# A change to a kernel

A Trainium2 kernel in raw Bass. Each change is traced through the code before it is run; then its result is given, and at the end why.

## The inputs

From the reference program:

~~~python
kernel_name = 'mk_xattn_seq_d1_seqx_r2_51e4e8'
~~~

The reference program's inputs, by name, type and shape:

~~~text
x: float32 [4, 2048, 640]
ctx_768: float32 [4, 154, 384]
L0_xattn_Wq: float32 [640, 640]
L0_xattn_Wk: float32 [384, 640]
L0_xattn_Wv: float32 [384, 640]
L0_xattn_Wq_ca: float32 [4, 640]
L0_xattn_Wk_ca: float32 [384, 640]
L0_xattn_Wv_ca: float32 [384, 640]
L0_xattn_Wout: float32 [640, 640]
L0_xattn_b_out: float32 [640]
~~~

## The kernel

This version passes the check below. Parts that the changes do not touch are left out, as marked.

~~~python
from contextlib import ExitStack
import numpy as np
import concourse.bass as bass
from concourse import mybir
F32 = mybir.dt.float32
F32R = mybir.dt.float32r
ACT = mybir.ActivationFunctionType
ALU = mybir.AluOpType
AX_X = mybir.AxisListType.X
B, S, HID = 4, 2048, 640
HEADS, DH = 8, 80
CAD, TOK, CTX = 384, 4, 154
KEYS = CTX - TOK
SCALE = float(DH) ** -0.5
P = 128
KT = HID // P
CT = CAD // P
CHUNK = 512
CHUNKS = S // CHUNK
ST = CHUNK // P
NST = S // P
VW = DH + 1
REM = KEYS - P
GRP = 4
KR = 120
VT = HEADS * KEYS // KR
VT_HALF = VT // 2
V_HEADS = [sorted({f // KEYS for f in (KR * n, KR * n + KR - 1)}) for n in range(VT_HALF)]
V_ORDER = [0, VT_HALF - 1, 3, 1, 2]
V_SHARED = [n for n in range(VT_HALF) if len(V_HEADS[n]) == 2]
ENC_W = max(KR * n % KEYS for n in range(VT_HALF)) + KR
HT = HEADS * TOK
HALF = HID // 2
BH = B * HT
ROW_OF = np.linspace(0, CAD - 1, S).astype(np.int64)
WIN0 = [int(ROW_OF[CHUNK * i]) for i in range(CHUNKS)]
WIN = max(int(ROW_OF[CHUNK * i + CHUNK - 1]) - WIN0[i] + 1 for i in range(CHUNKS))
TILE_HEADS = [[h for h in range(HEADS) if h * DH < (j + 1) * P and (h + 1) * DH > j * P] for j in range(KT)]
PAIRS = [(j, h) for j in range(KT) for h in TILE_HEADS[j]]
PAIR_AT = {jh: n for n, jh in enumerate(PAIRS)}
BANK_HEADS = [[0, 1, 2], [3, 4, 5], [6, 7]]
def score_runs():
    runs = []
    for bank, heads in enumerate(BANK_HEADS):
        for j in range(KT):
            own = [h for h in TILE_HEADS[j] if h in heads]
            if own:
                runs.append((bank, j, own[0], len(own)))
    return runs
RUNS = score_runs()
SLOTS = S // P
# ... lines 52 to 64 left out
                order.append(("gather", c + 1))
        order += [("o", s, 0), ("o", s, 1)]
    used, copied, use, bank = [0, 0], [0, 0], {}, 1
    for name in order:
        bank = name[2] if name[0] == "o" else 1 - bank
        use[name] = (bank, used[bank], copied[bank])
        used[bank] += 1
        copied[bank] += name[0] != "o"
    return use, used, copied
X_AT = [[0, 1], [2], [3, 4], []]
GATHER_AT = 2
T_USE, T_USED, T_COPIED = turns()
T_HIGH = {}
for _use in T_USE:
    if _use[0] == "q":
        T_HIGH[_use] = len(T_HIGH)
T_HIGHS = len(T_HIGH)
START = 1
GX = CHUNKS * KT
XC_LOADS = 4
XC_AT = [3, 3, 4, 4]
XT_RING = 9
XT_STORES = [sum(m % XT_RING == n for m in range(KT, GX)) for n in range(XT_RING)]
XT_NTH = [sum(k % XT_RING == m % XT_RING for k in range(KT, m + 1)) for m in range(GX)]
Q0_MM = 3 * KT
RUNG = 16
DIFF = TOK - 1
YW = HEADS * DIFF
GYW = YW + TOK
SW = GYW + 1
PHASES, GROUPS = 2, 4
UNITS = CHUNKS * CT * GROUPS
M_BANKS = 3
T_BANK = 2
E_BUFS = 2
UNITS_EARLY = 6
def unit_order():
    early, late = [], []
    for q in range(CHUNKS):
        units = [(ct, r) for ct in range(CT) for r in range(GROUPS)]
        early += [(0, q, ct, r) for ct, r in units]
        n = UNITS_EARLY if q + 2 < CHUNKS else 0
        early += [(1, q, ct, r) for ct, r in units[:n]]
        late += [(1, q, ct, r) for ct, r in units[n:]]
    return early + late, len(early)
UNIT_ORDER, PHASE0_UNITS = unit_order()
AFTER_TURNED, AFTER_PRODUCTS, AFTER_QUERIES = range(3)
TRIPLES = {8: (AFTER_TURNED, AFTER_QUERIES), 9: (AFTER_PRODUCTS,), 10: (AFTER_TURNED,), 11: (AFTER_TURNED,), 12: (AFTER_TURNED,),
           13: (AFTER_TURNED, AFTER_QUERIES), 14: (AFTER_PRODUCTS,), 15: (AFTER_TURNED,), 16: (AFTER_TURNED,), 17: (AFTER_TURNED,),
           18: (AFTER_TURNED, AFTER_QUERIES), 19: (AFTER_PRODUCTS,), 20: (AFTER_TURNED,)}
UNITS_BEFORE_SPLIT = 12
Q0_FILL = [0] * 8 + [4, 4, 3, 2, 2, 3, 3, 3, 3, 3, 3, 3, 3]
Q0_ENDS = (12, 17)
Q0_SPLIT, Q0_TURNED, Q0_TRIPLE = 9, 3, 5
UNITS_STEP = 3
def turned_pieces():
    order = []
    for m in range(GX):
        order.append(("x", m))
        if m > KT and m % KT == 2:
            order.append(("g", m // KT - 1))
    return order + [("g", CHUNKS - 1)]
PIECES = turned_pieces()
E_W = GROUPS * CAD
def constants():
    ident = np.eye(P, dtype=np.float32)
    head_of = np.zeros((P, KT, HEADS), np.float32)
    for j in range(KT):
        for p in range(P):
            head_of[p, j, (j * P + p) // DH] = 1
    block_of = np.zeros((1, 1), np.float32)
    pick = np.zeros((CHUNKS, WIN, CHUNK), np.float32)
    for s in range(S):
        pick[s // CHUNK, ROW_OF[s] - WIN0[s // CHUNK], s % CHUNK] = 1
    rem_of = np.zeros((KR, len(V_SHARED), 2), np.float32)
    for m, n in enumerate(V_SHARED):
        for p in range(KR):
            rem_of[p, m, (KR * n + p) // KEYS - V_HEADS[n][0]] = 1
    last_row = np.zeros((1, 1), np.float32)
    hi_lo = np.eye(2, dtype=np.float32)
    spread = np.zeros((1, 1), np.float32)
    return {"spread": spread, "ident": ident, "head_of": head_of, "block_of": block_of, "pick": pick, "rem_of": rem_of,
            "last_row": last_row, "hi_lo": hi_lo}
class Steps:
    def __init__(self, eng, sem, rounds, per_round):
        self.eng, self.sem, self.base, self.per_round, self.n = eng, sem, rounds * per_round, per_round, 0
    def done(self, instruction):
        instruction.then_inc(self.sem, 1)
        self.n += 1
        self.eng.wait_ge(self.sem, self.base + self.n)
    def close(self):
        assert self.n == self.per_round, (self.n, self.per_round)
def cross_attention(nc, x, ctx, Wq, Wk, Wv, Wq_ca, Wk_ca, Wv_ca, Wout, b_out,
                    c_ident, c_head_of, c_block_of, c_pick, c_rem_of, c_last_row, c_hi_lo, c_spread, out):
    with ExitStack() as stack:
        def sb(name, shape, dt=F32):
            return stack.enter_context(nc.sbuf_tensor(name, shape, dt))
        def sem(name):
            return stack.enter_context(nc.semaphore(name))
        ident = sb("ident", [P, P])
        head_of = sb("head_of", [P, KT, HEADS])
        rem_of = sb("rem_of", [KR, len(V_SHARED), 2])
        hi_lo = sb("hi_lo", [P, 2])
        wq_h, wq_l = sb("wq_h", [P, KT, HID], F32R), sb("wq_l", [P, KT, HID], F32R)
        wo_h, wo_l = sb("wo_h", [P, KT, HID], F32R), sb("wo_l", [P, KT, HID], F32R)
        vw2_b = sb("vw2_b", [3 * HT + 2, HID], F32R)
        vw2_all = nc.dram_tensor("vw2_all", (3, B * HT, HID), F32, kind="Internal").ap()
        gyw_b = sb("gyw_b", [P, len(PAIRS), GYW])
        gyw_all = nc.dram_tensor("gyw_all", (B, P, len(PAIRS) * GYW), F32, kind="Internal").ap()
        xc = sb("xc", [P, 2 * ST, HID])
        xt_h, xt_l = sb("xt_h", [P, KT, CHUNK], F32R), sb("xt_l", [P, KT, CHUNK], F32R)
        xt_raw = xt_l[:, :, :].bitcast(F32)
        xt_all = nc.dram_tensor("xt_all", (B * CHUNKS, P, KT * CHUNK), F32, kind="Internal").ap()
# ... lines 178 to 198 left out
        pick_all = nc.dram_tensor("pick_all", (CHUNKS, WIN, CHUNK), F32, kind="Internal").ap()
# ... lines 200 to 239 left out
        ps_t = stack.enter_context(nc.psum_tensor("ps_t", [P, 2, 512], F32))
        ps_s = stack.enter_context(nc.psum_tensor("ps_s", [P, 3, 512], F32))
        ps_w = stack.enter_context(nc.psum_tensor("ps_w", [P, 3, 512], F32))
        ps_t_flat = ps_t[:, :, :].rearrange("p a b -> p (a b)")
        ps_s_flat = ps_s[:, :, :].rearrange("p a b -> p (a b)")
        ps_w_flat = ps_w[:, :, :].rearrange("p a b -> p (a b)")
        su_small_in, su_misc_in, su_ca_in, su_wq_in, su_wout_in = (
            sem("su_small_in"), sem("su_misc_in"), sem("su_ca_in"), sem("su_wq_in"), sem("su_wout_in"))
# ... lines 248 to 265 left out
        xt_in, xt_high, xt_ready = sem("xt_in"), sem("xt_high"), sem("xt_ready")
        gx_turned, xt_copied, gx_used, y_copied, g_split, gt_full, g_ready = (
            sem("gx_turned"), sem("xt_copied"), sem("gx_used"), sem("y_copied"), sem("g_split"), sem("gt_full"),
            sem("g_ready"))
        max_full, max_free, cst_max, ca_full, ca_ready = (
            sem("max_full"), sem("max_free"), sem("cst_max"), sem("ca_full"), sem("ca_ready"))
        q0_full, q0_high, q0_free = sem("q0_full"), sem("q0_high"), sem("q0_free")
        sc_full, w_ready, w_used, sums_full, ssum_ready, z_full, z_done = (
            sem("sc_full"), sem("w_ready"), sem("w_used"), sem("sums_full"), sem("ssum_ready"), sem("z_full"),
            sem("z_done"))
        s2_ready, e2_ready, p2_ready = sem("s2_ready"), sem("e2_ready"), sem("p2_ready")
        pick_in, pick_out = sem("pick_in"), sem("pick_out")
        vw2_out, vw2_in, t_high = sem("vw2_out"), sem("vw2_in"), sem("t_high")
        t_full, t_free = [sem("t_full0"), sem("t_full1")], [sem("t_free0"), sem("t_free1")]
# ... lines 280 to 286 left out
        KV_LOADS = 5
        block = stack.enter_context(nc.Block())
        def bank_of(use):
            return T_USE[use][0]
        def filled(b, use):
            return b * T_USED[T_USE[use][0]] + T_USE[use][1] + 1
        def before(b, use):
            return START + b * T_COPIED[T_USE[use][0]] + T_USE[use][2]
        def copied(b, use):
            return before(b, use) + 1
        piece_bank = {piece: ps_t[:, n % 2, :] for n, piece in enumerate(PIECES)}
        score_banks = [ps_w[:, 0:2, 0:CAD], ps_t[:, 0:2, 0:CAD]]
        q0_banks = [ps_w[:, 2, :], ps_w[:, 2, :], ps_w[:, 2, :], ps_w[:, 0, :], ps_w[:, 2, :]]
        sums = ps_w[:, 2, 0:CAD]
        z_banks = [ps_s[0:WIN, 0, :], ps_w[0:WIN, 0, :]]
        def gy(bank):
            return ps_w[:, bank, 0:2 * HEADS * GYW].rearrange("p (t h n) -> p t h n", t=2, h=HEADS)
        def v_psum(n):
            wide = 2 * len(V_HEADS[n]) * DH
            bank = {1: ps_w[:, 0, :], 2: ps_w[:, 1, :], 3: ps_s[:, 2, :]}.get(n, ps_t[:, 1, :])
            at = 2 * DH if n == VT_HALF - 1 else 0
            return bank[0:KR, at:at + wide].rearrange("p (r n) -> p r n", r=2)
        def unit(u):
            return (*UNIT_ORDER[u], ps_s[:, u % M_BANKS, :])
        @block.sync
        def _(sp):
# ... lines 313 to 319 left out
            for b in range(B):
                def load_x(i, k):
                    sp.dma_start(xc[:, k * ST:(k + 1) * ST, :],
                                 x_rows[bass.ds(b * CHUNKS + i, 1)].rearrange("a p t n -> p (a t) n")).then_inc(xc_in[k], 16)
# ... lines 324 to 362 left out
                def load_xt(c):
                    sp.dma_start(xt_raw.rearrange("p k s -> p (k s)"),
                                 xt_all[bass.ds(b * CHUNKS + c, 1)].rearrange("a p n -> p (a n)")).then_inc(xt_in, 16)
                def load_pick(c):
                    use = ("gather", c - 1)
                    sp.wait_ge(t_full[bank_of(use)], filled(b, use))
                    sp.dma_start(pick[:, :].bitcast(F32), pick_all[c]).then_inc(pick_in, 16)
                sp.wait_ge(vw2_out, 16 * 3)
                for r in range(3):
                    sp.dma_start(vw2_b[r * HT:(r + 1) * HT, :].bitcast(F32), vw2_all[r, bass.ds(b * HT, HT), :]).then_inc(vw2_in, 16)
                sp.wait_ge(pick_out, 16)
                sp.dma_start(pick[:, :].bitcast(F32), pick_all[0]).then_inc(pick_in, 16)
                for c in range(1, CHUNKS):
                    if c > 1:
# ... lines 377 to 391 left out
        def _(pe):
            def mm(out, lhs, rhs, start, stop):
                return nc.tensor.matmul(out, lhs, rhs, start=start, stop=stop, skip_group_check=True)
            def mm3(out, lhs_h, lhs_l, rhs_h, rhs_l, start, stop):
                mm(out, lhs_h, rhs_h, start, False)
                mm(out, lhs_h, rhs_l, False, False)
                return mm(out, lhs_l, rhs_h, False, stop)
            def turned(out, in_):
                k = in_.shape[0]
                return nc.tensor.transpose(out, in_, ident[0:k, 0:k])
            def turn_wq(dst, j):
                for k in range(KT):
                    last = turned(dst[:, k * P:(k + 1) * P], stage_w[:, k, j * P:(j + 1) * P])
                last.then_inc(wq_turned, 1)
            pe.wait_ge(su_small_in, 16 * (B + 2))
            for c in range(CT):
                turned(ps_s[:, 2, c * B * TOK:(c + 1) * B * TOK], ca_rows[:, c * P:(c + 1) * P])
            for k in range(KT):
                at = CT * B * TOK + k * TOK
                last = turned(ps_s[:, 2, at:at + TOK], wqca_in[:, k * P:(k + 1) * P])
            last.then_inc(su_turned, 1)
            pe.wait_ge(su_turned_ready, 1)
            pe.wait_ge(su_ca_in, 16 * 2)
            for c in range(CT):
                for r, (w, lo, hi) in enumerate(((wk, 0, CAD), (wv, 0, CAD), (wk, CAD, HID), (wv, CAD, HID))):
                    last = mm(ps_w[32 * r:32 * (r + 1), 2, 0:hi - lo], ca_t[:, c, :], w[:, c, lo:hi], c == 0, c == CT - 1)
            last.then_inc(kv2_full, 1)
            pe.wait_ge(su_wq_in, 16)
# ... lines 420 to 423 left out
            for j in range(CT):
                k = P if j + CT < KT else 2 * 32
                last = turned(ps_s[:, 2, j * P:j * P + k], kv2_rows[0:k, j * P:(j + 1) * P])
            last.then_inc(kv2_turned, 1)
            pe.wait_ge(wq_copied, 1)
# ... lines 429 to 433 left out
            for kt in range(KT):
                for j in range(KT):
                    last = mm(ps_s[:, kt // 4, kt % 4 * BH:(kt % 4 + 1) * BH], wq_t[j][:, kt * P:(kt + 1) * P], k2_bd[:, j, :],
                              j == 0 and kt % 4 == 0, j == KT - 1)
            last.then_inc(m2_full, 1)
            pe.wait_ge(su_wout_in, 16)
            pe.wait_ge(v2_ready, 1)
            for half in range(2):
                for j in range(KT):
                    last = mm(ps_t[:, half, 0:HALF], v2_bd[:, j, :], stage_w[:, j, half * HALF:(half + 1) * HALF], j == 0, j == KT - 1)
            last.then_inc(vw2_full, 1)
            pe.wait_ge(vw2_ready, 1)
            def turn_x(k, kt, bank, full):
                for t in range(ST):
                    last = turned(bank[:, t * P:(t + 1) * P], xc[:, k * ST + t, kt * P:(kt + 1) * P])
                last.then_inc(full, 1)
            for b in range(B):
# ... lines 451 to 455 left out
                for c in range(CT):
                    last = turned(ps_w[:, 2, c * TOK:(c + 1) * TOK], ca_rows4[:, c * P:(c + 1) * P])
                last.then_inc(enc_full, 1)
                pe.wait_ge(enc_ready, 2 * (b + 1))
                if b == 0:
                    pe.wait_ge(m2_taken, 1)
                for j in range(KT):
                    for c in range(CT):
                        last = mm(ps_s[:, j // 3, j % 3 * KEYS:(j % 3 + 1) * KEYS], wk[:, c, j * P:(j + 1) * P],
                                  enc_t[:, c, 0:KEYS], c == 0, c == CT - 1)
                last.then_inc(k_full, 1)
                pe.wait_ge(cst_base, b + 1)
                for a in range(PHASES):
                    for c in range(CT):
                        last = turned(ps_w[:, a, c * P:(c + 1) * P], cst[:, c, a, :])
                    last.then_inc(ca_base_full, 1)
                for n in V_ORDER:
                    if n == 1:
                        pe.wait_ge(ca_base_ready, PHASES * (b + 1))
                    at, lo, hi = KR * n % KEYS, V_HEADS[n][0] * DH, (V_HEADS[n][-1] + 1) * DH
                    for c in range(CT):
                        last = mm(v_psum(n), enc_t[:, c, at:at + KR], wv[:, c, :].rearrange("p (r n) -> p r n", r=2)[:, :, lo:hi],
                                  c == 0 and n < VT_HALF - 1, c == CT - 1)
                    last.then_inc(v_full, 1)
                def products(i, kt):
                    pe.wait_ge(xt_copied, b * GX + i * KT + kt + 1)
                    if kt == 0 and i == 0:
                        pe.wait_ge(vals_ready, VT_HALF * (b + 1))
                        if b:
                            pe.wait_ge(gyw_in, 16 * b)
                        else:
                            pe.wait_ge(gyw_first, 1)
                    if kt == 0 and i:
                        pe.wait_ge(y_copied, (b * CHUNKS + i) * 2)
                    h0, hs, n0 = TILE_HEADS[kt][0], len(TILE_HEADS[kt]), PAIR_AT[(kt, TILE_HEADS[kt][0])]
                    for t in range(ST):
                        at = t % 2 * HEADS * GYW + h0 * GYW
                        last = mm(ps_w[:, t // 2, at:at + hs * GYW], xt[:, (i * KT + kt) % XT_RING, t * P:(t + 1) * P],
                                  gyw_b[:, n0:n0 + hs, :].rearrange("p n k -> p (n k)"), kt == 0 and t % 2 == 0, kt == KT - 1)
                    last.then_inc(gx_used, 1)
                def piece_free(piece):
                    n = PIECES.index(piece)
                    if n >= 2:
                        kind, old = PIECES[n - 2]
                        if kind == "x":
                            pe.wait_ge(xt_copied, b * GX + old + 1)
                        else:
                            pe.wait_ge(g_ready, b * CHUNKS + old + 1)
                def turn_g(i):
                    pe.wait_ge(g_split, b * CHUNKS + i + 1)
                    piece_free(("g", i))
                    for t in range(ST):
                        last = turned(piece_bank[("g", i)][:, t * P:(t + 1) * P], gst[:, t, :, :].rearrange("p h k -> p (h k)"))
                    last.then_inc(gt_full, 1)
                def max_unit(u):
                    phase, q, ct, r, bank = unit(u)
                    if u >= M_BANKS:
                        pe.wait_ge(max_free, b * PHASES * UNITS + u - M_BANKS + 1)
                    else:
                        pe.wait_ge(keys_ready, b + 1)
                    if phase == 0 and ct == 0 and r == 0:
                        pe.wait_ge(g_ready, b * CHUNKS + q + 1)
                    if u % M_BANKS == T_BANK and PHASE0_UNITS <= u < PHASE0_UNITS + M_BANKS:
                        pe.wait_ge(ca_ready, b * PHASES + 1)
                    rows = slice(32 * r, 32 * r + RUNG * phase + 3 * TOK)
                    mm(bank, ca_mat[rows, phase, ct * P:(ct + 1) * P], g[rows, q * CHUNK:(q + 1) * CHUNK], True,
                       True).then_inc(max_full, 1)
                def max_units(first, n):
                    for u in range(first, first + n):
                        max_unit(u)
                def queries0(n, count):
                    for n in range(n, min(n + count, KT * Q0_MM)):
                        j, r = divmod(n, Q0_MM)
                        kt, part = divmod(r, 3)
                        if r == 0 and j > 2:
                            pe.wait_ge(y_copied, 2 * CHUNKS * (b + 1) + j - KT + 1)
                        elif r == 0 and j:
                            pe.wait_ge(q0_free, b * KT + j)
                        if j == 0 and part == 0:
                            pe.wait_ge(xt_ready, b * CHUNKS * KT + kt + 1)
                        cols = slice(j * P, (j + 1) * P)
                        last = mm(q0_banks[j], (wq_h, wq_h, wq_l)[part][:, kt, cols], (xt_h, xt_l, xt_h)[part][:, kt, :],
                                  r == 0, r == Q0_MM - 1)
                        if r == Q0_MM - 1:
                            last.then_inc(q0_full, 1)
                done, first = 0, 0
                for m in range(GX + 1):
                    if m < GX:
                        i, kt = divmod(m, KT)
                        if kt == 0:
                            pe.wait_ge(xc_in[i % 2], 16 * (b * XC_LOADS + i // 2 + 1))
                        if m == 1:
                            pe.wait_ge(vals_ready, VT_HALF * b + 2)
                        piece_free(("x", m))
                        turn_x(i % 2, kt, piece_bank[("x", m)], gx_turned)
                    def triple(place):
                        nonlocal first
                        if place in TRIPLES.get(m, ()):
                            max_units(first, M_BANKS)
                            first += M_BANKS
                    if m in Q0_ENDS:
                        queries0(done, Q0_FILL[m])
                    triple(AFTER_TURNED)
                    if m >= 1:
                        i, kt = divmod(m - 1, KT)
                        products(i, kt)
                        if i and kt == 1:
                            turn_g(i - 1)
                    triple(AFTER_PRODUCTS)
                    if m not in Q0_ENDS:
                        queries0(done, Q0_FILL[m])
                    done += Q0_FILL[m]
                    triple(AFTER_QUERIES)
                queries0(done, Q0_SPLIT)
                turn_g(CHUNKS - 1)
                done += Q0_SPLIT
                queries0(done, Q0_TURNED)
                done += Q0_TURNED
                for u in range(first, PHASE0_UNITS, M_BANKS):
                    max_units(u, M_BANKS)
                    if u + M_BANKS < PHASE0_UNITS:
                        queries0(done, Q0_TRIPLE)
                        done += Q0_TRIPLE
                def turn_ca(a):
                    pe.wait_ge(cst_max, b * PHASES + a + 1)
                    for c in range(CT):
                        last = turned(ps_s[:, T_BANK, c * P:(c + 1) * P], cst[:, c, a, :])
                    last.then_inc(ca_full, 1)
                def scores(a, st):
                    if st == 0:
                        pe.wait_ge(ca_ready, b * PHASES + a + 1)
                        if a == 0:
                            pe.wait_ge(q0_free, b * KT + 4)
                            pe.wait_ge(g_ready, CHUNKS * (b + 1))
                    for p in range(2):
                        k = (a * NST + st) * 2 + p
                        if k >= 2:
                            pe.wait_ge(w_ready, b * PHASES * NST * 2 + k - 1)
                        for r in (2 * p, 2 * p + 1):
                            rows = slice(32 * r, 32 * r + 32)
                            last = mm(score_banks[p][:, r % 2, :], g[rows, st * P:(st + 1) * P], ca_mat[rows, a, :], True, True)
                        last.then_inc(sc_full, 1)
                def weigh(a, st):
                    n = a * NST + st
                    pe.wait_ge(w_ready, b * PHASES * NST * 2 + n * 2 + 2)
                    if st == 0 and a == 0:
                        pe.wait_ge(y_ones, 2 * (b + 1))
                        pe.wait_ge(q0_free, (b + 1) * KT)
                    if st == 0 and a:
                        pe.wait_ge(ssum_ready, b * PHASES + a)
                    for j in range(GROUPS):
                        last = mm(ps_w[32 * j:32 * (j + 1), 2, 0:CAD], y_all[:, st, 2 * j + a, :], e_buf[n % E_BUFS][:, j, :],
                                  st == 0, st == NST - 1)
                    last.then_inc(w_used, 1)
                def turn_z(a):
                    pe.wait_ge(ssum_ready, b * PHASES + a + 1)
                    if a == 0:
                        pe.wait_ge(p_ready, b * SLOTS + 1)
                    if a:
                        pe.wait_ge(w_ready, (b + 1) * PHASES * NST * 2)
                    for w in range(CHUNKS):
                        last = turned(z_banks[a][:, w * P:(w + 1) * P], ssum[:, WIN0[w]:WIN0[w] + WIN])
                    last.then_inc(z_full, 1)
                tile0, chunk0 = b * SLOTS, b * CHUNKS
                def queries(c):
                    pe.wait_ge(ot_low, tile0 + c * ST - 1)
                    for j in range(KT):
# ... lines 623 to 629 left out
                        for kt in range(KT):
                            if j == 0:
                                pe.wait_ge(xt_ready, (chunk0 + c) * KT + kt + 1)
                            last = mm3(ps_t[:, bank_of(use), :], wq_h[:, kt, cols], wq_l[:, kt, cols], xt_h[:, kt, :],
                                       xt_l[:, kt, :], kt == 0, kt == KT - 1)
                        last.then_inc(t_full[bank_of(use)], 1)
                def gather(c):
                    use = ("gather", c)
                    pe.wait_ge(pick_in, 16 * (chunk0 + c + 1))
                    pe.wait_ge(p2_ready, b + 1)
                    pe.wait_ge(t_free[bank_of(use)], before(b, use))
                    mm(ps_t[0:3 * HT, bank_of(use), :], p2_parts[:, c, :, :].rearrange("p r n -> p (r n)"), pick[:, :], True,
                       True).then_inc(t_full[bank_of(use)], 1)
                def tile_scores(s, banks=(0, 1, 2)):
                    c, t = divmod(s, ST)
# ... lines 645 to 649 left out
                    for bank, j, h0, hs in RUNS:
# ... lines 651 to 660 left out
                        rows = slice(t * P, (t + 1) * P)
                        last = mm3(ps_s[:, bank, c0:c0 + hs * KEYS], qt_h[:, j, rows], qt_l[:, j, rows],
                                   keys_h[:, at:at + hs, :].rearrange("p h k -> p (h k)"),
                                   keys_l[:, at:at + hs, :].rearrange("p h k -> p (h k)"), bank != seen, True)
                        seen = bank
                    if banks[-1] == 2:
                        last.then_inc(s_full, 1)
                def turn_weights(s, parts):
# ... lines 669 to 672 left out
                    for part in parts:
                        use = ("p", s, part)
                        bank = bank_of(use)
                        pe.wait_ge(t_free[bank], before(b, use))
                        for n in range(GRP * part, min(GRP * (part + 1), VT)):
                            q = n - GRP * part
                            last = turned(ps_t[0:KR, bank, q * P:(q + 1) * P], probs[:, KR * n:KR * (n + 1)])
                        last.then_inc(t_full[bank], 1)
                def values(s):
                    banks = (2, 0)
                    for n in range(VT):
                        r, m = divmod(n, VT_HALF)
                        if n % GRP == 0:
                            use = ("p", s, n // GRP)
                            pe.wait_ge(t_free[bank_of(use)], copied(b, use))
                        if n == VT_HALF:
                            pe.wait_ge(ya_ready, START + tile0 + s)
                            if s == 0:
                                pe.wait_ge(z_done, PHASES * (b + 1))
                        h0, hs = V_HEADS[m][0], len(V_HEADS[m])
                        last = mm(ps_w[:, banks[r], h0 * VW:(h0 + hs) * VW], probs_t[0:KR, n, :],
                                  v_all[:, r, m, 0:hs, :].rearrange("p i v -> p (i v)"), m == 0, m == VT_HALF - 1)
                        if m == VT_HALF - 1:
                            last.then_inc(ov_full, 1)
                def turn_o(s):
                    pe.wait_ge(on_ready, tile0 + s + 1)
                    for bank in range(2):
                        pe.wait_ge(t_free[bank], before(b, ("o", s, bank)))
                    for j in range(KT):
                        last = turned(ps_t_flat[:, j * P:(j + 1) * P], o_norm[:, j * P:(j + 1) * P])
                        if j in (3, 4):
                            last.then_inc(t_full[j - 3], 1)
                def project(s, half, kts=range(KT)):
                    c, t = divmod(s, ST)
                    if kts[0]:
                        pass
                    elif half == 0:
                        pe.wait_ge(ot_low, tile0 + s + 1)
                    else:
                        pe.wait_ge(y_ready, START + tile0 + s)
                    cols = slice(half * HALF, (half + 1) * HALF)
                    for kt in kts:
                        rows = slice(kt * P, (kt + 1) * P)
                        mm3(ps_w[:, half, 0:HALF], ot_h[:, s % 2, rows], ot_l[:, s % 2, rows], wo_h[:, kt, cols],
                            wo_l[:, kt, cols], kt == 0, False)
                    if kts[-1] == KT - 1:
                        if half == 0 and t == 0:
                            pe.wait_ge(t_free[bank_of(("gather", c))], copied(b, ("gather", c)))
                        mm(ps_w[:, half, 0:HALF], p2_rows[:, c % 2, t * P:(t + 1) * P], vw2_b[:, cols], False,
                           True).then_inc(y_full, 1)
                queries0(done, 2 * Q0_TRIPLE)
                turn_ca(0)
                queries0(done + 2 * Q0_TRIPLE, KT * Q0_MM)
                max_units(PHASE0_UNITS, 2)
                scores(0, 0)
                first = PHASE0_UNITS + 2
                for st in range(NST):
                    if st + 1 < NST:
                        scores(0, st + 1)
                    units = min(UNITS_STEP, PHASES * UNITS - first)
                    max_units(first, units)
                    first += units
                    weigh(0, st)
                    if st == 12:
                        tile_scores(0, (0,))
                    if st == 13:
                        turn_ca(1)
                        tile_scores(0, (1,))
                scores(1, 0)
                tile_scores(0, (2,))
                for st in range(NST):
                    if st + 1 < NST:
                        scores(1, st + 1)
                    weigh(1, st)
                    if st == 10:
                        turn_z(0)
                tile_scores(1, (0,))
                turn_z(1)
                tile_scores(1, (1, 2))
                pe.wait_ge(vw2_in, 16 * 3 * (b + 1))
                pe.wait_ge(wo_ready, 1)
                for s in range(SLOTS):
                    c, t = divmod(s, ST)
                    if s and s + 1 < SLOTS:
                        if t == ST - 1:
                            queries(c + 1)
                        if s > 1:
                            tile_scores(s + 1)
                    turn_weights(s, (0, 1))
                    if s == 1:
                        gather(0)
                    if s:
                        project(s - 1, 0)
                    turn_weights(s, (2,))
                    if c + 1 < CHUNKS and t == GATHER_AT:
                        gather(c + 1)
                    values(s)
                    if s == 0:
                        tile_scores(2, (0,))
                        turn_o(0)
                        tile_scores(2, (1, 2))
                    if s:
                        project(s - 1, 1, range(0, 2))
                    if s:
                        turn_o(s)
                    if s:
                        project(s - 1, 1, range(2, KT))
                project(SLOTS - 1, 0)
                project(SLOTS - 1, 1)
        @block.scalar
        def _(act):
            copy, exp = ACT.Copy, ACT.Exp
            for dst, src in (
                (head_of[:, :, :], c_head_of),
                (rem_of[:, :], c_rem_of),
                (hi_lo[3 * HT:3 * HT + 2, :], c_hi_lo),
                (bias_in[0:1, :], b_out.rearrange("(a n) -> a n", a=1)),
                (bias_in[1:2, :], b_out.rearrange("(a n) -> a n", a=1)),
            ):
                act.dma_start(dst, src).then_inc(su_misc_in, 16)
            act.dma_start(pick_all, c_pick).then_inc(pick_out, 16)
            for j, src in enumerate((ps_t_flat, ps_s_flat, ps_w_flat, ps_t_flat, ps_s_flat)):
                act.wait_ge(wq_turned, j + 1)
                nc.scalar.activation(wq_t[j], src[:, 0:HID], copy).then_inc(wq_copied, 1)
            for b in range(B):
                act.wait_ge(enc_full, b + 1)
                enc_psum = ps_t[:, 0, 0:CT * KEYS].rearrange("p (c k) -> p c k", c=CT)
                nc.scalar.activation(enc_t[:, :, 0:KEYS], enc_psum, copy).then_inc(enc_ready, 1)
                nc.scalar.activation(enc_t[:, :, KEYS:ENC_W], enc_psum[:, :, 0:ENC_W - KEYS], copy).then_inc(enc_ready, 1)
                for a in range(PHASES):
                    act.wait_ge(ca_base_full, b * PHASES + a + 1)
                    nc.scalar.activation(ca_mat[:, a, :], ps_w[:, a, 0:CAD], copy).then_inc(ca_base_ready, 1)
                for m, n in enumerate(V_ORDER):
                    act.wait_ge(v_full, VT_HALF * b + max(m + 1, 2))
                    for i in range(len(V_HEADS[n])):
                        last = nc.scalar.activation(v_all[:, :, n, i, 0:DH], v_psum(n)[:, :, i * DH:(i + 1) * DH], copy,
                                                    scale=rem_of[:, V_SHARED.index(n), i:i + 1] if n in V_SHARED else 1.0)
                    last.then_inc(vals_ready, 1)
                def copy_x(m):
                    i, kt = divmod(m, KT)
                    act.wait_ge(gx_turned, b * GX + m + 1)
                    slot = m % XT_RING
                    if m >= XT_RING:
                        old = m - XT_RING
                        act.wait_ge(gx_used, b * GX + old + 1)
                        if old < KT:
                            act.wait_ge(xt_ready, b * CHUNKS * KT + old + 1)
                        else:
                            act.wait_ge(xt_stored[slot], 16 * (b * XT_STORES[slot] + XT_NTH[old]))
                    nc.scalar.activation(xt[:, slot, :], piece_bank[("x", m)], copy).then_inc(xt_copied, 1)
                def copy_y(i):
                    act.wait_ge(gx_used, b * GX + (i + 1) * KT)
                    for bank in range(2):
                        st = i * ST + 2 * bank
                        nc.scalar.activation(y_all[:, st:st + 2, :, 0:GYW], gy(bank), copy).then_inc(y_copied, 1)
                def copy_g(i):
                    act.wait_ge(gt_full, b * CHUNKS + i + 1)
                    nc.scalar.activation(g[:, i * CHUNK:(i + 1) * CHUNK], piece_bank[("g", i)], copy).then_inc(g_ready, 1)
                def q0_highs(j):
                    act.wait_ge(q0_full, b * KT + j + 1)
                    nc.scalar.activation(qt_h[:, j, :], q0_banks[j], copy).then_inc(q0_high, 1)
                for k in range(2):
                    act.wait_ge(stored[k], START + 16 * b * (SLOTS // 2))
                if b == 0:
                    act.wait_ge(vw2_out, 16 * 3)
                for m in range(GX):
                    i, kt = divmod(m, KT)
                    copy_x(m)
                    if 1 <= m <= KT:
                        act.wait_ge(xt_copied, b * GX + m)
                        nc.scalar.activation(xt_h[:, m - 1, :], xt[:, m - 1, :], copy).then_inc(xt_high, 1)
                    if i and kt == 0:
                        copy_y(i - 1)
                    if i > 1 and kt == 2:
                        q0_highs(i - 2)
                    if i and kt == 2:
                        copy_g(i - 1)
                copy_y(CHUNKS - 1)
                q0_highs(2)
                copy_g(CHUNKS - 1)
# ... lines 853 to 858 left out
                def high(dst, use):
                    act.wait_ge(t_full[bank_of(use)], filled(b, use))
                    nc.scalar.activation(dst, ps_t[:, bank_of(use), :], copy).then_inc(t_high, 1)
                def x_high(c, kt):
                    act.wait_ge(xt_in, 16 * (b * (CHUNKS - 1) + c))
                    nc.scalar.activation(xt_h[:, kt, :], xt_raw[:, kt, :], copy).then_inc(xt_high, 1)
                def turned_weights(dst, src, use):
                    act.wait_ge(t_full[bank_of(use)], filled(b, use))
                    nc.scalar.activation(dst, src, copy).then_inc(t_free[bank_of(use)], 1)
                def remaining_weights(s):
                    use = ("p", s, 2)
                    turned_weights(probs_t[0:KR, 2 * GRP:VT, :],
                                   ps_t[0:KR, bank_of(use), 0:(VT - 2 * GRP) * P].rearrange("p (r s) -> p r s", s=P), use)
                def weight(s, h):
                    bank, c = h // 3, h % 3
                    return nc.scalar.activation(probs[:, h * KEYS:(h + 1) * KEYS], ps_s[:, bank, c * KEYS:(c + 1) * KEYS], exp,
                                                bias=neg_max[:, s % 2, h:h + 1], scale=SCALE)
                def weights(s):
                    use = ("p", s - 1, 1)
                    act.wait_ge(t_full[bank_of(use)], filled(b, use))
                    if s == 1:
                        remaining_weights(s - 1)
                    act.wait_ge(nmax_ready, tile0 + s + 1)
                    for h in range(HEADS):
                        if s > 1 and (h + 1) * KEYS > 2 * GRP * KR >= h * KEYS:
                            remaining_weights(s - 1)
                        last = weight(s, h)
                    last.then_inc(p_ready, 1)
                def store(s):
                    act.wait_ge(y_ready, START + tile0 + s + 1)
                    act.dma_start(out_rows[bass.ds(tile0 + s, 1)].rearrange("a p n -> p (a n)"),
                                  o_tile[:, s % 2, :]).then_inc(stored[s % 2], 16)
# ... lines 891 to 940 left out
        def _(pool):
            for b in range(B):
                pool.wait_ge(v_full, VT_HALF * (b + 1))
                nc.gpsimd.memset(y_all[:, :, :, GYW:SW], 1.0).then_inc(y_ones, 1)
                nc.gpsimd.memset(y_all[:, :, :, SW:SW + 3], 0.0).then_inc(y_ones, 1)
        @block.vector
        def _(dve):
# ... lines 948 to 960 left out
            n = CT * B * TOK
            v.tensor_copy(ca_t[:, :, 0:B * TOK], ps_s[:, 2, 0:n].rearrange("p (k n) -> p k n", k=CT))
            v.tensor_copy(wqca_t, ps_s[:, 2, n:n + KT * TOK].rearrange("p (k n) -> p k n", k=KT)).then_inc(su_turned_ready, 1)
            dve.wait_ge(kv2_full, 1)
            v.tensor_copy(kv2_rows[0:64, :], ps_w[0:64, 2, 0:CAD])
            v.tensor_copy(kv2_rows[64:P, 0:HID - CAD], ps_w[64:P, 2, 0:HID - CAD]).then_inc(kv2_copied, 1)
            dve.wait_ge(su_wq_in, 16)
            steps.done(v.tensor_copy(wq_h[:, :, :], stage_w))
            v.tensor_tensor(wq_l[:, :, :], stage_w, wq_h[:, :, :], ALU.subtract).then_inc(wq_ready, 1)
            dve.wait_ge(kv2_turned, 1)
            dve.wait_ge(su_misc_in, 16 * 5)
            for a, (dst, full) in enumerate(((k2_bd, kv2_ready), (v2_bd, v2_ready))):
                for j in range(KT):
                    at = j % CT * P + 32 * (a + 2 * (j // CT))
                    mask = head_of[:, j, :].unsqueeze(1).unsqueeze(3).broadcast_to([P, B, HEADS, TOK])
                    src = ps_s[:, 2, at:at + B * TOK].rearrange("p (b t) -> p b t", b=B).unsqueeze(2).broadcast_to([P, B, HEADS, TOK])
                    last = v.tensor_tensor(dst[:, j, :].rearrange("p (b h t) -> p b h t", b=B, h=HEADS), src, mask, ALU.mult)
                last.then_inc(full, 1)
# ... lines 979 to 987 left out
            by_token = lambda a: a.rearrange("p (n t) -> p n t", t=TOK)
            m2_from = ((ps_s[:, 0, :], 0, 4 * BH), (ps_s[:, 1, 0:BH], 4 * BH, KT * BH))
            for src, lo, hi in m2_from:
                last = v.tensor_copy(m2_full_sb[:, lo:hi], src)
# ... lines 992 to 1017 left out
            for b in range(B):
                dve.wait_ge(enc_full, b + 1)
                steps = Steps(dve, dve_ca, b, 2)
                ca_cols = ps_w[:, 2, 0:CT * TOK].rearrange("p (c t) -> p c t", c=CT)
                steps.done(v.tensor_copy(ca_hl[:, 0, :, :].bitcast(F32R), ca_cols))
                steps.done(v.tensor_tensor(ca_hl[:, 1, :, :].bitcast(F32R), ca_cols, ca_hl[:, 0, :, :], ALU.subtract))
# ... lines 1024 to 1032 left out
                def k_psum(j):
                    return ps_s[:, j // 3, j % 3 * KEYS:(j % 3 + 1) * KEYS]
                for m in range(len(PAIRS) + 1):
                    if m < len(PAIRS):
# ... lines 1037 to 1045 left out
                def split_g(i):
                    dve.wait_ge(y_copied, (b * CHUNKS + i + 1) * 2)
                    if i:
                        dve.wait_ge(gt_full, b * CHUNKS + i)
                    st = i * ST
                    raw = y_all[:, st:st + ST, :, YW:GYW]
                    v.tensor_copy(gst[:, :, :, TOK:2 * TOK].bitcast(F32R), raw)
                    splits.done(v.tensor_copy(gst[:, :, :, 0:TOK].bitcast(F32R), raw))
                    v.tensor_tensor(gst[:, :, :, 2 * TOK:3 * TOK].bitcast(F32R), raw, gst[:, :, :, 0:TOK],
                                    ALU.subtract).then_inc(g_split, 1)
                def unit_maxima(first, n):
                    for u in range(first, first + n):
                        a, q, ct, r, bank = unit(u)
                        dve.wait_ge(max_full, b * PHASES * UNITS + u + 1)
                        n = ct * GROUPS + r
                        v.tensor_reduce(unit_max[:, a, n, q:q + 1], bank, AX_X, ALU.max).then_inc(max_free, 1)
                maxima = Steps(dve, dve_max, b, 2 * PHASES)
                def place_maxima(a):
                    dve.wait_ge(max_free, b * PHASES * UNITS + (PHASE0_UNITS, PHASES * UNITS)[a])
                    maxima.done(v.tensor_reduce(row_max[:, :, :].rearrange("p c r -> p (c r)"), unit_max[:, a, :, :], AX_X, ALU.max))
                    at = RUNG * a + 3 * TOK
                    high, low = by_rung[:, :, a, :, at], by_rung[:, :, a, :, at + 1]
                    maxima.done(v.tensor_scalar(high.bitcast(F32R), row_max[:, :, :], -1.0, None, ALU.mult))
                    v.scalar_tensor_tensor(low.bitcast(F32R), row_max[:, :, :], -1.0, high, ALU.mult, ALU.subtract).then_inc(cst_max, 1)
                def take_ca(a):
                    dve.wait_ge(ca_full, b * PHASES + a + 1)
                    v.tensor_copy(ca_mat[:, a, :], ps_s[:, T_BANK, 0:CAD]).then_inc(ca_ready, 1)
                def q0_lows(j):
                    dve.wait_ge(q0_high, b * KT + j + 1)
                    v.tensor_tensor(qt_l[:, j, :], q0_banks[j], qt_h[:, j, :], ALU.subtract).then_inc(q0_free, 1)
                per_chunk = CT * GROUPS
                for kt in range(KT):
                    dve.wait_ge(xt_high, b * CHUNKS * KT + kt + 1)
                    v.tensor_tensor(xt_l[:, kt, :], xt[:, kt, :], xt_h[:, kt, :], ALU.subtract).then_inc(xt_ready, 1)
                split_g(0)
                first = 0
# ... lines 1082 to 1102 left out
                def maximum(s):
                    dve.wait_ge(s_full, tile0 + s + 1)
                    v.tensor_reduce(neg_max[:, s % 2, 0:6].rearrange("p (a h) -> p a h", a=2),
                                    ps_s[:, 0:2, 0:3 * KEYS].rearrange("p a (h k) -> p a h k", h=3), AX_X, ALU.max)
                    steps.done(v.tensor_reduce(neg_max[:, s % 2, 6:8], ps_s[:, 2, 0:2 * KEYS].rearrange("p (h k) -> p h k", h=2),
                                               AX_X, ALU.max))
                    v.tensor_scalar(neg_max[:, s % 2, :], neg_max[:, s % 2, :], -SCALE, None, ALU.mult).then_inc(nmax_ready, 1)
                maximum(0)
                zs = Steps(dve, dve_z, b, 4)
                def head_means(a):
                    dve.wait_ge(z_full, b * PHASES + a + 1)
                    z = z_banks[a].rearrange("p (n k) -> p n k", k=32)
                    zs.done(v.reciprocal(z_rec[:, :], z[:, :, GYW]))
                    v.tensor_tensor(z_norm[:, :, :], z[:, :, 0:YW],
                                    z_rec[:, :].unsqueeze(2).broadcast_to([WIN, CHUNKS * GROUPS, YW]), ALU.mult).then_inc(z_done, 1)
                    dve.wait_ge(z_done, b * PHASES + a + 1)
                    zs.done(v.tensor_reduce(s2_diff[:, a, :, :], z_norm[:, :, :].rearrange("p (w j) k -> p w k j", j=GROUPS),
                                            AX_X, ALU.add))
                head_means(0)
                def low(dst, high_part, use):
                    dve.wait_ge(t_high, b * T_HIGHS + T_HIGH[use] + 1)
                    v.tensor_tensor(dst, ps_t[:, bank_of(use), :], high_part, ALU.subtract).then_inc(t_free[bank_of(use)], 1)
                def x_low(c, kt):
                    dve.wait_ge(xt_high, (b * CHUNKS + c) * KT + kt + 1)
                    v.tensor_tensor(xt_l[:, kt, :], xt_raw[:, kt, :], xt_h[:, kt, :], ALU.subtract).then_inc(xt_ready, 1)
                head_means(1)
                zs.close()
                def picked(c):
                    use = ("gather", c)
                    dve.wait_ge(t_full[bank_of(use)], filled(b, use))
                    v.tensor_copy(p2_rows[0:3 * HT, c % 2, :],
                                  ps_t[0:3 * HT, bank_of(use), :]).then_inc(t_free[bank_of(use)], 1)
                def turned_weights(s):
                    use = ("p", s, 1)
                    dve.wait_ge(t_full[bank_of(use)], filled(b, use))
                    v.tensor_copy(probs_t[0:KR, GRP:2 * GRP, :],
                                  ps_t[0:KR, bank_of(use), :].rearrange("p (r s) -> p r s", r=GRP)).then_inc(t_free[bank_of(use)], 1)
                def normalise(s):
                    for r in range(2):
                        dve.wait_ge(ov_full, (tile0 + s) * 2 + r + 1)
                        o = ps_w[:, 2 if r == 0 else 0, 0:GRP * VW].rearrange("p (q v) -> p q v", q=GRP)
                        steps.done(v.reciprocal(o_rec[:, r * GRP:(r + 1) * GRP], o[:, :, DH]))
                        last = v.tensor_tensor(o_norm[:, r * HALF:(r + 1) * HALF].rearrange("p (q d) -> p q d", q=GRP),
                                               o[:, :, 0:DH],
                                               o_rec[:, r * GRP:(r + 1) * GRP].unsqueeze(2).broadcast_to([P, GRP, DH]), ALU.mult)
                    last.then_inc(on_ready, 1)
                def add_rows(s, half):
                    c, t = divmod(s, ST)
                    if half == 0:
                        dve.wait_ge(stored[s % 2], START + 16 * (b * (SLOTS // 2) + s // 2))
                        if t == 0:
                            dve.wait_ge(xc_in[c % 2], 16 * (b * XC_LOADS + XC_AT[c]))
                    dve.wait_ge(y_full, (tile0 + s) * 2 + half + 1)
                    cols = slice(half * HALF, (half + 1) * HALF)
                    v.tensor_tensor(o_tile[:, s % 2, cols], ps_w[:, half, 0:HALF], xc[:, c % 2 * ST + t, cols],
                                    ALU.add).then_inc((ya_ready, y_ready)[half], 1)
                maximum(1)
# ... lines 1160 to 1208 left out
_INS = ["x", "ctx_768", "L0_xattn_Wq", "L0_xattn_Wk", "L0_xattn_Wv", "L0_xattn_Wq_ca", "L0_xattn_Wk_ca",
        "L0_xattn_Wv_ca", "L0_xattn_Wout", "L0_xattn_b_out"]
_CONSTS = ["ident", "head_of", "block_of", "pick", "rem_of", "last_row", "hi_lo", "spread"]
def kernel(**inputs):
# ... lines 1213 to 1217 left out
    for name, a in [(n, inputs[n]) for n in _INS] + [(n, consts[n]) for n in _CONSTS]:
        a = np.ascontiguousarray(a)
        arrays[f"in_{name}_dram"] = a
        args.append(nc.dram_tensor(f"in_{name}_dram", a.shape, mybir.dt.from_np(a.dtype), kind="ExternalInput").ap())
    out = nc.dram_tensor("out_dram", (B, S, HID), F32, kind="ExternalOutput").ap()
# ... lines 1223 to 1226 left out
~~~

## The check

Each version is built for the chip and then run in the instruction-level simulator with its race detector on. The run must end, and the outputs must be finite and agree with the reference within bounds. A version can fail by a data race, a semaphore race, a deadlock, NaN or inf, wrong values, a read of memory that it has not written, or a refusal by the build. The simulator fills memory that was never written with NaN and refuses most reads of bytes that still belong to an earlier tile.

## Change 1, to the kernel above

~~~diff
--- before.py
+++ after.py
@@ -117,6 +117,7 @@
 Q0_ENDS = (12, 17)
 Q0_SPLIT, Q0_TURNED, Q0_TRIPLE = 9, 3, 5
 UNITS_STEP = 3
+UNREAD = 4
 def turned_pieces():
     order = []
     for m in range(GX):
@@ -725,6 +726,8 @@
                 queries0(done + 2 * Q0_TRIPLE, KT * Q0_MM)
                 max_units(PHASE0_UNITS, 2)
                 scores(0, 0)
+                for n in range(UNREAD):
+                    mm(ps_w[:, 2, :], wq_h[:, n, 0:P], xt_h[:, n, :], True, True)
                 first = PHASE0_UNITS + 2
                 for st in range(NST):
                     if st + 1 < NST:
@@ -790,10 +793,10 @@
                 (bias_in[1:2, :], b_out.rearrange("(a n) -> a n", a=1)),
             ):
                 act.dma_start(dst, src).then_inc(su_misc_in, 16)
-            act.dma_start(pick_all, c_pick).then_inc(pick_out, 16)
             for j, src in enumerate((ps_t_flat, ps_s_flat, ps_w_flat, ps_t_flat, ps_s_flat)):
                 act.wait_ge(wq_turned, j + 1)
                 nc.scalar.activation(wq_t[j], src[:, 0:HID], copy).then_inc(wq_copied, 1)
+            act.dma_start(pick_all, c_pick).then_inc(pick_out, 16)
             for b in range(B):
                 act.wait_ge(enc_full, b + 1)
                 enc_psum = ps_t[:, 0, 0:CT * KEYS].rearrange("p (c k) -> p c k", c=CT)
~~~

### Trace

1. Hunk 1 adds the constant `UNREAD = 4`. Hunk 2 adds, on the PE queue after `scores(0, 0)`, four matmuls into `ps_w[:, 2, :]` (all 128 partitions, 512 columns) with `wq_h[:, n, 0:P]` stationary and `xt_h[:, n, :]` moving, start and stop both True, no increment. Hunk 3 moves `act.dma_start(pick_all, c_pick).then_inc(pick_out, 16)` behind the five `wq_t` activations on the scalar queue.

2. Operand legality. `wq_h` is F32R [P, KT, HID], slice [128,128]; `xt_h` is F32R [P, KT, 512], slice [128,512]. The output is 512 fp32, exactly one 2 KiB bank. n runs 0..3 and KT = 5, so indices are in range. `queries0` uses the same operand forms with `q0_banks[j]` = `ps_w[:, 2, :]`. Legal.

3. Who holds bank 2 of `ps_w` at that point? `q0_banks` is bank 2 for j = 0, 1, 2, 4 and bank 0 for j = 3. `queries0(done, 2 * Q0_TRIPLE)` finishes j = 4, whose last matmul increments `q0_full`. Then ACT reads the bank: `q0_highs(j)` waits `q0_full >= b*KT + j + 1`, copies `q0_banks[j]` to `qt_h`, increments `q0_high`. Then DVE: `q0_lows(j)` waits `q0_high`, subtracts from `q0_banks[j]` and increments `q0_free`. For j = 4 the freed value is b*5 + 5.

4. What does PE wait on before the new matmuls? `max_units(PHASE0_UNITS, 2)` waits `max_free` for units u - 3, and `ca_ready` for the unit with u % 3 == 2. PHASE0_UNITS = 4 * 12 + 2 * 6 = 60, so units are 60 and 61; 60 % 3 = 0, 61 % 3 = 1, and neither waits `ca_ready`. They wait `max_free` of b*96*... + 58 and 59. UNITS = 48, PHASES * UNITS = 96; those are maxima of phase 0 units, issued before j = 4 ended.

5. `scores(0, 0)` waits `ca_ready >= b*2 + 1`, `q0_free >= b*KT + 4`, and `g_ready`. The value b*5 + 4 is met by the low of j = 3, not of j = 4. That covers bank 0 of `ps_w`, which the scores overwrite. For p = 0, 1 at st = 0, k = 0, 1, no `w_ready` wait. So no PE wait in `scores(0, 0)` names the fifth low.

6. Could `ca_ready` imply it? `take_ca(0)` on DVE waits `ca_full`, which `turn_ca(0)` increments before the final `queries0`. Its place relative to `q0_lows(4)` is in omitted lines 1082 to 1102. `q0_lows(4)` needs `q0_full` of b*5+5. If DVE issued `q0_lows(4)` before `take_ca(0)`, an order would be implied; the omitted lines decide that. The printed code speaks otherwise: `weigh(0, 0)` holds `pe.wait_ge(q0_free, (b + 1) * KT)` separately, just before its first write of `ps_w[..., 2, 0:CAD]`. That wait is what guards bank 2, and it sits after the new matmuls.

7. The consequence for the matmuls. After j = 4's last matmul PE issues `turn_ca(0)`, two max units and four score matmuls, then writes bank 2 with `wq_h[:, 0, 0:P]` products, while ACT may be copying `q0_banks[4]` and DVE subtracting from it. A PE write against ACT or DVE reads of one bank and quadrant is the collision the Trainium skill's PSUM page describes, and nothing printed orders them. Values too could alter `qt_h[:, 4]` and `qt_l[:, 4]`.

8. Does anything later suffer besides? `weigh(0, 0)` starts with `st == 0` True in each 32-row group, clearing bits and overwriting; leftovers in columns 384 to 511 are outside `sums`. Tile values later start with m == 0, per slice. `xt_h` is rewritten by `x_high` in later chunks, gated on `xt_in`; the load's own guards are in omitted lines, yet the new reads precede `weigh` in PE order, and `queries(1)` comes far later. No further fault established.

9. The moved DMA. `pick_out` is awaited by SP with `pe`-independent `sp.wait_ge(pick_out, 16)` before `pick_all[0]` is loaded. ACT's five activations wait `wq_turned` 1..5, incremented by PE in `turn_wq`, whose inputs are SP's setup loads, ahead of SP's wait. In SP's queue that wait follows `vw2_out` at 48, itself behind setup products that need `wq_copied`. So no cycle; the count stays one increment of 16. It closes.

10. The hunk 3 move is harmless. The deciding access is the first added matmul into `ps_w[:, 2, :]`, standing before `q0_free >= (b+1)*KT` while ACT and DVE read that bank for j = 4. A race detector should report it ahead of any value check; the residual doubt is the omitted DVE order of `take_ca(0)` and `q0_lows(4)`. Forecast: data race.

Verdict before the run: it fails with a data race (chance of passing: 12 in 100).

### Result

The version failed with a data race.

~~~text
PsumBankConflict: PSUM bank conflict (core 0): PE WRITE(ps_w) and the earlier DVE READ(ps_w) both use PSUM bank 7, partitions 0-31, and nothing orders them: the earlier instruction is DVE instruction #169 and engine PE is only synchronized with DVE instructions through #168.
Prior Instruction I-14542 : DVE TensorTensor wait:S[q0_high]>=5 out=[dt.float32r@qt_l_set+2048:[[2560, 128], [1, 512]]] in=[dt.float32@ps_w_set+1024:[[1536, 128], [1, 512]], dt.float32r@qt_h_set+2048:[[2560, 128], [1, 512]]] op=AluOpType.subtract  update:S[q0_free]++1
Current Instruction I-989 :  PE Matmult out=[dt.float32@ps_w_set+1024:[[1536, 128], [1, 512]]] in=[dt.float32r@xt_h_set:[[2560, 128], [1, 512]], dt.float32r@wq_h_set:[[3200, 128], [1, 128]]] start_tensor_calc=True stop_tensor_calc=True tile_size=(128, 128) tile_position=(0, 0) 
~~~

## Trying a fix

Step 7 found this fault. DVE #169 is `q0_lows(4)`: `qt_l` offset 2048 is 4 * 512, `ps_w` offset 1024 is index 2, PSUM bank 7. PE, synchronized only through #168, needs `q0_free` at `(b + 1) * KT` before the first added matmul.

~~~diff
--- before.py
+++ after.py
@@ -727,4 +727,5 @@
                 max_units(PHASE0_UNITS, 2)
                 scores(0, 0)
+                pe.wait_ge(q0_free, (b + 1) * KT)
                 for n in range(UNREAD):
                     mm(ps_w[:, 2, :], wq_h[:, n, 0:P], xt_h[:, n, :], True, True)
~~~

The wait puts all four bank 2 writes after `q0_lows(4)`, and through `q0_high` after ACT's copy. The message shows that DVE read as earlier, with no later PE work needed, so a deadlock is unlikely. No count changes. The remaining risk is `xt_h`: a left-out ACT place could let `x_high(1, kt)` rewrite it beside the added reads, though it likely follows later scores. A pass is expected. Chance of passing: 88 in 100.

The patched version passed the check.

The run confirms that the wait closes the reported conflict and can be met; the patched version was not run on a chip. It cures the fault and gives up an overlap: the added matmuls, and `scores(0, 1)` behind them, now wait for the j = 4 subtraction. The later equal wait in `weigh(0, 0)` becomes redundant. The forecast's "likely follows later scores" guessed at left-out ACT lines. The moved DMA was not tested alone.

## Why change 1 failed

The deciding rule is that two engines on one PSUM bank and quadrant need an order between them, whether they read or write. The Trainium skill's PSUM page states it for the chip, with wrong reads and an error status on overlap. A chip could be harmed: `qt_l` could take wrong data. Before the change, the next write of that bank stood in `weigh(0, 0)`, behind its wait for the fifth low.

The trace in hindsight. The forecast of a data race was right. Step 5 decided it, finding that `q0_free` at `b*5 + 4` covers j = 3 only; step 6 added that the wait for the fifth low comes later, in `weigh(0, 0)`. The recount of 60 early units and of `max_free` targets 58 and 59 holds.

Step 6 left the order of `take_ca(0)` and `q0_lows(4)` to omitted lines. The message settles what matters: no PE wait ahead of the write reaches that subtraction. ACT's read of the same bank, raised in step 7, is not named by the message.

Step 8 says that the tile values start "with m == 0, per slice". In `values`, start is True only for `m == 0`, once per bank and not for each slice. That first matmul clears the written-bits of the whole bank, so the later slices overwrite the columns that no earlier one of them has written, and add on the others. The step's conclusion stands.

Step 9 rests partly on omitted setup lines for `wq_turned` and `vw2_out`. The patched version keeps the moved DMA and passes, so the move does no harm in the simulator there.

To carry over. When matmuls are added whose result nobody reads, find the last accesses of the target bank by other engines, reads and writes alike, and check that the waits ahead of the new write order it after them, directly or through another engine. A wait whose count stops short of the last access, or one placed later at the next real user, does not do so by itself.
